# A change to a kernel

A Trainium2 kernel in raw Bass. Each change is traced through the code before it is run; then its result is given, and at the end why.

## The inputs

The reference program's inputs, by name, type and shape:

~~~text
x: float32 [16, 128, 256]
ctx_2048: float32 [16, 128, 256]
L0_attn_Wq: float32 [256, 256]
L0_attn_bq: float32 [256]
L0_attn_Wk: float32 [256, 256]
L0_attn_bk: float32 [256]
L0_attn_Wv: float32 [256, 256]
L0_attn_bv: float32 [256]
L0_attn_Wo: float32 [256, 256]
L0_attn_bo: float32 [256]
L0_attn_Wi: float32 [256, 1]
L0_attn_bi: float32 [1]
L0_xattn_ssm_kernel: float32 [16, 256]
L0_xattn_D: float32 [16]
L0_ffn_gate_w: float32 [16, 256]
L0_ffn_w1: bfloat16 [16, 176, 256]
L0_ffn_w2: bfloat16 [16, 256, 176]
L0_ffn_w3: bfloat16 [16, 176, 256]
L0_ffn_sw1: bfloat16 [352, 256]
L0_ffn_sw2: bfloat16 [256, 352]
L0_ffn_sw3: bfloat16 [352, 256]
~~~

## The kernel

This version passes the check below. Parts that the changes do not touch are left out, as marked.

~~~python
from contextlib import ExitStack
import concourse.bass as bass
from concourse import mybir
F32 = mybir.dt.float32
BF16 = mybir.dt.bfloat16
ALU = mybir.AluOpType
ACT = mybir.ActivationFunctionType
AX = mybir.AxisListType
P = 128
B, S, D = 16, 128, 256
C = D // P
NH, HD = 16, 16
KEEP = 32
GROUPS = NH // 4
# ... lines 15 to 17 left out
HEADS, HEAD = 16, 8
DIAG = HEAD // 2 + 1
WRAP = HEAD + DIAG - 1
BH = B // 2
E, TOP, I = 16, 2, 176
KI = I // 2
SI = 2 * I
SP_ = [(0, P), (P, P), (2 * P, SI - 2 * P)]
# ... lines 26 to 38 stand in the diff
        def ps(name, shape, dt=F32):
            return ctx.enter_context(nc.psum_tensor(name, shape, dt))
# ... lines 41 to 46 stand in the diff
        headmask = cst[:, C_HM:C_HM + 8]
        roomy = sb("roomy", [P, E * 2 * D])
        wq, wk, wv, wo = (roomy[:, k * C * D:(k + 1) * C * D].rearrange("p (c n) -> p c n", c=C) for k in range(4))
        colb = sb("colb", [P, 5])
        bqs = sb("bqs", [P, C])
        rowb = sb("rowb", [P, 3, D])
        xall = sb("xall", [P, B, D])
# ... lines 54 to 57 left out
        chosen = sb("chosen", [P, B])
# ... lines 59 to 75 stand in the diff
        attn = sb("attn", [P, D])
        attnT = sb("attnT", [P, C, S])
        res = [sb(f"res{j}", [P, D]) for j in range(2)]
# ... lines 79 to 91 left out
        kv = [room[:, j * C * NKV:(j + 1) * C * NKV].rearrange("p (c b d i) -> p c b d i", c=C, b=BH, d=DIAG)
# ... lines 93 to 99 stand in the diff
        x2r = [sb(f"x2r{j}", [P, D]) for j in range(2)]
# ... lines 101 to 112 left out
        w13s = sb("w13s", [P, C, E, 2 * I])
        w2s = roomy[0:KI, :].rearrange("p (e k n) -> p e k n", e=E, k=2)
        sw13s = sb("sw13s", [P, C, 2 * SI])
        sw2s = sb("sw2s", [P, 3, D])
# ... lines 117 to 122 stand in the diff
        bestix = sb("bestix", [P, B, 8], mybir.dt.uint32)
# ... lines 124 to 145 left out
        hid = [late(I) for j in range(2)]
# ... lines 147 to 154 stand in the diff
        rs3 = sb("rs3", [P, B])
        x2d = nc.dram_tensor("x2d", (B, S, D), F32).ap()
        x2Td = nc.dram_tensor("x2Td", (B, P, C, S), F32).ap()
        xsd = nc.dram_tensor("xsd", (NT * P, D), F32).ap()
        ysd = nc.dram_tensor("ysd", (NT * P, D), F32).ap()
# ... lines 160 to 171 stand in the diff
        p_back = p_o[:, 0:256]
        p_logit = p_8[:, 0:E]
        p_rank, p_sum = p_o[:, :], p_y[:, :]
        p_a, p_b = p_kv[:, 0:SI], p_q[:, :, :].rearrange("p c s -> p (c s)")[:, 0:SI]
        p_hT = p_s[:, 0:3 * S].rearrange("p (k s) -> p k s", k=3)
        p_z = p_t[:, 0:2, :].rearrange("p g s -> p (g s)")
        p_xs = p_x
# ... lines 179 to 187 stand in the diff
        xall_in = sem("xall_in")
        x_in = [sem(f"x_in{j}") for j in range(2)]
        imp_done = sem("imp_done")
        setup = sem("setup")
# ... lines 192 to 195 left out
        count_done = sem("count_done")
# ... lines 197 to 207 stand in the diff
        n_out = sem("n_out")
        z_ready = sem("z_ready")
        t_done = sem("t_done")
        p_ready = sem("p_ready")
        o_done = sem("o_done")
        attn_ready = sem("attn_ready")
        a_done = sem("a_done")
        aT_ready = sem("aT_ready")
        y_done = sem("y_done")
        xbo_ready = sem("xbo_ready")
        res_ready = sem("res_ready")
# ... lines 219 to 221 left out
        x1_ready = sem("x1_ready")
        out_sem = sem("out_sem")
        x1T_done = sem("x1T_done")
# ... lines 225 to 248 left out
        ffn_in = sem("ffn_in")
# ... lines 250 to 275 left out
        fin = sem("fin")
# ... lines 277 to 286 left out
        y_in = [sem(f"y_in{k}") for k in range(SLOTS)]
        x2_stored = [sem(f"x2_stored{j}") for j in range(2)]
        x_v = x.rearrange("b s d -> s b d")
        out_v = out.rearrange("b s d -> s b d")
# ... lines 291 to 299 stand in the diff
            if known(b):
                return ap[b]
            names = "pqrs"[:len(ap.shape) - 1]
            part = ap[(bass.ds(b, 1),) + (slice(None),) * (len(ap.shape) - 1)]
# ... lines 304 to 309 stand in the diff
                    step(h, f, h % 2)
# ... lines 311 to 314 left out
        def known(b):
            return isinstance(b, int)
# ... lines 317 to 340 stand in the diff
                    if h == 0:
# ... lines 342 to 345 left out
                sp.dma_start(ctxr[j][:, :, :, :], at(ctxd, h)).then_inc(head_in[j], 16)
                row = kerd[one(h), D - P + 1:D - P + 2]
                sp.dma_start(toe[j][:, :], bass.AP(row.tensor, row.offset, [[1, P], [1, 2 * P]])).then_inc(head_in[j], 16)
            steps(sp, load_head, n=HEADS, last=0)
            def load_x1(b, j):
# ... lines 351 to 354 left out
                sp.dma_start(x1s[j][:, :], at(x1d, b)).then_inc(x1_back[j], 16)
                if not (known(b) and b < 3):
                    store_x2(b - 3, 1 - j)
            def store_x2(b, j):
                sp.wait_ge(x2_ready, b + 1)
                sp.dma_start(at(x2d, b), x2r[j][:, :]).then_inc(x2_stored[j], 16)
                sp.wait_ge(x2T_ready, b + 1)
                sp.dma_start(at(x2Td, b), x2T[j][:, :, :]).then_inc(x2T_stored[j], 16)
# ... lines 363 to 369 left out
            def load_x2T(b, j):
# ... lines 371 to 374 left out
                sp.dma_start(x2T[j][:, :, :], at(x2Td, b)).then_inc(x2T_in[j], 16)
# ... lines 376 to 378 left out
            def load_tile(t, j):
# ... lines 380 to 383 left out
                sp.dma_start(xs[j][:, :], at(xs_v, t)).then_inc(xs_in[j], 16)
                if not (known(t) and t < 3):
                    store_tile(t - 3, 1 - j)
            def store_tile(t, j):
                sp.wait_ge(ys_ready, t + 1)
                sp.dma_start(at(ys_v, t), ys[j][:, :]).then_inc(ys_stored[j], 16)
# ... lines 390 to 392 left out
            for k in range(0, B, SLOTS):
                sp.wait_ge(out_ready, k + SLOTS)
                sp.dma_start(out_v[:, k:k + SLOTS, :], x2all[:, k:k + SLOTS, :]).then_inc(out_stored, 16)
# ... lines 396 to 440 stand in the diff
                for c in range(C):
# ... lines 442 to 502 stand in the diff
                pe.wait_ge(kv_made, u + 1)
# ... lines 504 to 506 left out
                pe.matmul(p_conv[f][0], toe[j][:, 0:P], k[0], start=True, stop=True)
# ... lines 508 to 514 stand in the diff
            def route(b, j):
# ... lines 516 to 545 left out
            pe.matmul(p_sum, cst[:, C_ONES:C_ONES + P], hot[:, :, :].rearrange("p n e -> p e n"), start=True, stop=True).then_inc(rank_done, 1)
# ... lines 547 to 613 left out
            def tile(t, j):
                more = not (known(t) and t == NT - 1)
# ... lines 616 to 623 left out
        def _(v):
            done = [0]
            def chain(ins):
# ... lines 627 to 648 stand in the diff
            v.wait_ge(impT_done, 1)
            chain(v.tensor_copy(impT[:, 0, :], p_y[0:B, 0:P]))
# ... lines 651 to 655 left out
            v.tensor_copy(chosen[:, :], p_s[:, 0:B]).then_inc(maskT_copied, 1)
            v.wait_ge(maskT_copied, 1)
            v.wait_ge(count_done, 1)
            chain(v.tensor_tensor(place[:, :], chosen[:, :], p_o[:, 0:B], ALU.mult))
# ... lines 660 to 737 stand in the diff
                u = h * 2 + f
# ... lines 739 to 753 left out
            def sums(h, f, j):
                for c in range(C):
                    dst = conv[:, f * BH:(f + 1) * BH, c, h * HEAD:(h + 1) * HEAD] if known(h) else \
# ... lines 757 to 762 left out
            last.then_inc(setup, 1)
            v.wait_ge(setup, 4)
            v.wait_ge(x1q_ready, B)
            def step(h, f, j):
                products(h, f, j)
                if f == 1:
                    sums(h, 0, j)
                elif not (known(h) and h == 0):
                    sums(h - 1, 1, 1 - j)
# ... lines 772 to 774 left out
            def second(b, j):
# ... lines 776 to 779 left out
                v.tensor_tensor(res2[j][:, :], p_back, x1s[j][:, :], ALU.add).then_inc(res2_ready, 1)
# ... lines 781 to 788 left out
            def x2(b, j):
# ... lines 790 to 792 left out
                v.tensor_scalar(x2r[j][:, :], res2[j][:, :], mv[j][:, 0:1], rstd[j][:, 0:1], ALU.subtract,
                                ALU.mult).then_inc(x2_ready, 1)
# ... lines 795 to 855 left out
            v.tensor_tensor(wts[:, :, :], sg[:, :, :],
                            sgsum[:, :].rearrange("p (b o) -> p b o", o=1).to_broadcast([P, B, TOP]),
                            ALU.mult).then_inc(wts_ready, 1)
            v.wait_ge(x2all_in, 16)
            def shared_h(b, j):
                v.wait_ge(ssil_ready, b + 1)
                v.tensor_tensor(sh[:, :], ssil[:, :], p_b, ALU.mult).then_inc(sh_ready, 1)
            def shared_z(b, j):
                v.wait_ge(z_done, b + 1)
                v.tensor_tensor(z0[:, one(b), :].rearrange("p o d -> p (o d)"), p_z,
                                x2all[:, one(b), :].rearrange("p o d -> p (o d)"), ALU.add).then_inc(z0_ready, 1)
# ... lines 867 to 872 left out
            def hidden(t, j):
                v.wait_ge(sil_ready, t + 1)
                v.tensor_tensor(hid[j][:, :], sil[j][:, :], p_ab[j][:, I:2 * I], ALU.mult).then_inc(hid_ready, 1)
# ... lines 876 to 888 left out
            def four(k, f):
                for b in range(k, k + SLOTS):
                    f(b).then_inc(fin, 1)
# ... lines 892 to 901 stand in the diff
                for b in range(k, k + SLOTS):
                    last = v.bn_aggr(mv3[:, b, :], st3[:, b, :])
                last.then_inc(mv3_ready, 1)
                v.wait_ge(rs3_ready, k // SLOTS + 1)
                for b in range(k, k + SLOTS):
                    v.tensor_scalar(x2all[:, b, :], z0[:, b, :], mv3[:, b, 0:1], rs3[:, b:b + 1], ALU.subtract,
                                    ALU.mult).then_inc(out_ready, 1)
# ... lines 909 to 952 stand in the diff
                    a.wait_ge(back_done, b - 1)
                if known(b):
                    a.copy(convr[j][:, :, :], conv[:, b, :, :]).then_inc(convr_ready, 1)
                else:
                    a.copy(convr[j][:, :, :], conv[:, bass.ds(b, 1), :, :].rearrange("p o c s -> p (o c) s")).then_inc(convr_ready, 1)
                if not (known(b) and b < 2):
                    x2T_copy(b - 2, j)
            def x2T_copy(b, j):
# ... lines 961 to 963 left out
                a.copy(x2T[j][:, :, :], p_x[:, :, :]).then_inc(x2T_ready, 1)
# ... lines 965 to 968 left out
            a.activation(sg[:, :, :], best[:, :, 0:TOP], ACT.Sigmoid).then_inc(sg_ready, 1)
# ... lines 970 to 972 left out
            def shared_hT(b, j):
                a.wait_ge(shT_done, b + 1)
                a.copy(shT[:, 0:2, :], p_hT[:, 0:2, :])
                a.copy(shT[0:SP_[2][1], 2, :], p_hT[0:SP_[2][1], 2, :]).then_inc(shT_ready, 1)
# ... lines 977 to 982 left out
            def xsT_copy(t, j):
                a.wait_ge(xsT_done, t + 1)
                a.copy(xsT[j][:, :, :], p_xs[:, :, :]).then_inc(xsT_ready, 1)
# ... lines 986 to 988 left out
            def hidT_copy(t, j):
                a.wait_ge(hidT_done, t + 1)
                a.copy(hidT[j][:, :, :], p_hid).then_inc(hidT_ready, 1)
            xsT_copy(0, 0)
            silu(0, 0)
            def tile(t, j):
                more = not (known(t) and t == NT - 1)
# ... lines 996 to 1002 left out
        def _(g):
            g.memset(kerp[:, :], 0.0).then_inc(ker_zero, 1)
            g.wait_ge(ker_zero, 1)
            g.dma_start(kerp[:, D:2 * D], ker).then_inc(ker_in, 16)
            g.dma_start(skipc[:, :], skip).then_inc(ker_in, 16)
            g.wait_ge(ker_in, 32)
            g.tensor_tensor(kerp[:, D:D + 1], kerp[:, D:D + 1], skipc[:, :], ALU.add).then_inc(ker_sum, 1)
            g.wait_ge(ker_sum, 1)
            g.dma_start(kerd, kerp[:, :]).then_inc(ker_out, 16)
            g.memset(zeros[:, :], 0.0).then_inc(zero_ready, 1)
            g.wait_ge(zero_ready, 1)
            g.dma_start(xsd.rearrange("(p t) d -> p t d", p=P),
                        zeros[:, :].rearrange("p (o d) -> p o d", o=1).to_broadcast([P, NT, D])).then_inc(xsd_zeroed, 16)
            g.dma_start(gw[:, :, :], gate).then_inc(ffn_in, 16)
            g.dma_start(w13s[:, :, :, :], w13).then_inc(ffn_in, 16)
# ... lines 1018 to 1036 stand in the diff
                g.wait_ge(head_in[j], 32 + 32 * (h // 2) if known(h) else (h - j) * 16 + 32)
                if not (known(h) and h < 1):
                    g.wait_ge(conv_done, u - 1)
                for c in range(C):
                    k = ctxr[j][:, c, f * BH:(f + 1) * BH, 0:HEAD]
                    a0 = bass.AP(k.tensor, k.offset, [list(k.ap[0]), [WRAP, BH], [0, DIAG], [1, HEAD]])
                    a1 = bass.AP(k.tensor, k.offset, [list(k.ap[0]), [WRAP, BH], [1, DIAG], [1, HEAD]])
# ... lines 1044 to 1047 left out
            g.dma_start(w2s, w2).then_inc(w2_in, 16)
            def norm2(b, j):
                g.wait_ge(mv2_ready, b + 1)
                g.tensor_tensor(vare[:, :], mv[j][:, 1:2], half[:, 0:1], ALU.add).then_inc(pool, 1)
# ... lines 1052 to 1054 left out
            def norm3(k):
                r = slice(k * SLOTS, (k + 1) * SLOTS)
                g.wait_ge(mv3_ready, k + 1)
                g.tensor_tensor(ve3[:, r], mv3[:, r, 1], half[:, 0:1].to_broadcast([P, SLOTS]), ALU.add
                                ).then_inc(ve3_ready, 1)
                g.wait_ge(ve3_ready, k + 1)
                g.tensor_tensor(rs3[:, r], ve3[:, r], half[:, 1:2].to_broadcast([P, SLOTS]), ALU.pow
                                ).then_inc(rs3_ready, 1)
# ... lines 1063 to 1065 left out
            for n in range(NB):
                g.indirect_dma_start(xsd, bass.IndirectOffsetOnAxis(pos[:, n:n + 1], 0), x2all[:, n // TOP, :], None
                                     ).then_inc(scattered, 16)
# ... lines 1069 to 1083 stand in the diff
    i = np.arange(P)
    t[:, C_ID:C_ID + P] = np.eye(P)
    t[:, C_TRI:C_TRI + P] = i[:, None] <= i[None, :]
# ... lines 1087 to 1099 stand in the diff
    from concourse.bass_utils import run_bass_kernel_spmd
    nc = bacc.Bacc("TRN2", target_bir_lowering=False, num_devices=1)
    a = {k: np.asarray(v) for k, v in inputs.items()}
    x = a["x"]
# ... lines 1104 to 1109 stand in the diff
        ).transpose(1, 4, 3, 0, 2)),
        "ker": a["L0_xattn_ssm_kernel"],
# ... lines 1112 to 1132 left out
~~~

## The check

Each version is built for the chip and then run in the instruction-level simulator with its race detector on. The run must end, and the outputs must be finite and agree with the reference within bounds. A version can fail by a data race, a semaphore race, a deadlock, NaN or inf, wrong values, a read of memory that it has not written, or a refusal by the build. The simulator fills memory that was never written with NaN and refuses most reads of bytes that still belong to an earlier tile. The race detector takes semaphore waits and drains, with what follows from them, as order. Queue order serves between TensorE's matmuls and transposes, except in the row-tile case below; on another engine it does not order a compute instruction's write after an earlier compute instruction's read, whatever the distance. It also counts as data races, when nothing orders them, two engines on one PSUM bank and 32-partition quadrant, reads included; two matmuls from different row tiles of one tiling mode into one bank and quadrant; and two Pool instructions in which different Q7 cores both read or both write the same 16 partitions, the cores being counted from each operand's start partition. A wait on an engine's compute instruction covers its earlier compute instructions. Most reads of SBUF or PSUM bytes last written under another tensor's name are refused, padding included.

## Change 1, to the kernel above

~~~diff
--- before.py
+++ after.py
@@ -26,13 +26,12 @@
 NB = B * TOP
 NT = NB + E - 1
 ROWS = DIAG + 2 * 3
-C_ID, C_TRI, C_IOTA, C_HM, C_ONES, C_E = 0, 128, 256, 288, 296, 424
-C_STRI = C_E + GROUPS * P
+C_ID, C_TRI, C_IOTA, C_HM, C_ONES, C_STRI = 0, 128, 256, 288, 296, 424
 C_N = C_STRI + P
 C_M = C_N + 64
 C_NEW = C_M + 16
 C_W = C_NEW + E * NB
-def decoder_layer(nc, x, xT, ctxd, ker, skip, Wq, Wk, Wv, Wo, cols, rows, consts, gate, w13, w2, sw13, sw2, out):
+def decoder_layer(nc, x, constb, xT, ctxd, ker, skip, Wq, Wk, Wv, Wo, cols, rows, consts, gate, w13, w2, sw13, sw2, out):
     with ExitStack() as ctx:
         def sb(name, shape, dt=F32):
             return ctx.enter_context(nc.sbuf_tensor(name, shape, dt))
@@ -41,6 +40,9 @@
         def sem(name):
             return ctx.enter_context(nc.semaphore(name))
         cst = sb("cst", [P, C_W])
+        cstb = sb("cstb", [P, P + GROUPS * P], BF16)
+        identb = cstb[:, 0:P]
+        headrow = cstb[0:2 * NH, P:P + GROUPS * P]
         ident = cst[:, C_ID:C_ID + P]
         tri = cst[:, C_TRI:C_TRI + P]
         iota = cst[:, C_IOTA:C_IOTA + KEEP]
@@ -59,17 +61,15 @@
         place = sb("place", [P, B])
         pick = sb("pick", [P, B, KEEP])
         half = sb("half", [P, 2])
-        xr = [sb(f"xr{j}", [P, D]) for j in range(2)]
         xTr = [sb(f"xTr{j}", [P, C, S]) for j in range(2)]
         xbo = [sb(f"xbo{j}", [P, D]) for j in range(2)]
-        xsel = sb("xsel", [P, C, KEEP])
         qT = [sb(f"qT{j}", [P, C, S]) for j in range(2)]
         kbd = [sb(f"kbd{j}", [P, C, 8, KEEP]) for j in range(2)]
-        vbd = [sb(f"vbd{j}", [P, GROUPS, 4, HD + 1]) for j in range(2)]
+        neg2 = [sb(f"neg2{j}", [P, 2, NH], BF16) for j in range(2)]
         negm = [sb(f"negm{j}", [P, NH]) for j in range(2)]
         zero_e = [sb(f"zero_e{j}", [P, NH]) for j in range(2)]
         mx = sb("mx", [P, NH])
-        negT = sb("negT", [NH, S])
+        negT = sb("negT", [2 * NH, S], BF16)
         probs = sb("probs", [P, GROUPS, S])
         den = sb("den", [P, NH])
         rec = sb("rec", [P, NH])
@@ -93,7 +93,12 @@
               for j in range(2)]
         prod = [[room[:, 2 * C * NKV + (j * C + c) * NPR:2 * C * NKV + (j * C + c + 1) * NPR].rearrange(
             "p (b s i) -> p b s i", b=BH, s=ROWS) for c in range(C)] for j in range(2)]
-        conv = sb("conv", [P, B, C, S])
+        VBN = B * NH * (HD + 1)
+        shared_room = sb("shared_room", [P, VBN + 2 * C * B * KEEP])
+        vbd = shared_room[:, 0:VBN].rearrange("p (b g r d) -> p b g r d", b=B, g=GROUPS, r=4)
+        xsel = shared_room[:, VBN:VBN + C * B * KEEP].rearrange("p (c n) -> p c n", c=C)
+        keyT = shared_room[:, VBN + C * B * KEEP:VBN + 2 * C * B * KEEP].rearrange("p (c n) -> p c n", c=C)
+        conv = shared_room[:, 0:B * D].rearrange("p (b c s) -> p b c s", b=B, c=C)
         convr = [sb(f"convr{j}", [P, C, S]) for j in range(2)]
         x1s = [sb(f"x1s{j}", [P, D]) for j in range(2)]
         res2 = [sb(f"res2{j}", [P, D]) for j in range(2)]
@@ -117,6 +122,7 @@
         zeros = sb("zeros", [P, D])
         x2T = [sb(f"x2T{j}", [P, C, S]) for j in range(2)]
         x2all = xall
+        junk = w13s[:, :, :, :].rearrange("p c e n -> p (c e n)")[:, 0:B * D].rearrange("p (b d) -> p b d", b=B)
         z0 = conv[:, :, :, :].rearrange("p b c s -> p b (c s)")
         logit = sb("logit", [P, B, E])
         best = sb("best", [P, B, 8])
@@ -147,8 +153,8 @@
         hidT = [late(2, P)[0:KI] for j in range(2)]
         ys = [late(D) for j in range(2)]
         SLOTS = 4
-        yg = [sb(f"yg{k}", [P, TOP, D]) for k in range(SLOTS - 1)]
-        yg.append(pick[:, :, :].rearrange("p b k -> p (b k)").rearrange("p (t d) -> p t d", t=TOP))
+        yg = w13s[:, :, :, :].rearrange("p c e n -> p (c e n)")[:, 0:B * TOP * D].rearrange(
+            "p (b t d) -> p b t d", b=B, t=TOP)
         st3 = sb("st3", [P, B, 6])
         mv3 = sb("mv3", [P, B, 2])
         ve3 = sb("ve3", [P, B])
@@ -160,12 +166,15 @@
         kerd = nc.dram_tensor("kerd", (HEADS, 2 * D), F32).ap()
         x1d = nc.dram_tensor("x1d", (B, S, D), F32).ap()
         p_kv = ps("p_kv", [P, 512])
-        p_q = ps("p_q", [P, C, 256])
-        p_s = ps("p_s", [P, 512])
+        p_qs = ps("p_qs", [P, 2, 512])
+        p_q = p_qs[:, 0, :].rearrange("p (c s) -> p c s", c=C)
+        p_s = p_qs[:, 1, :]
+        p_valq = p_qs[:, :, :].rearrange("p a (c s) -> p (a c) s", c=C)
         p_t = ps("p_t", [P, GROUPS, S])
         p_o = ps("p_o", [P, 512])
         p_y = ps("p_y", [P, 512])
-        p_x = ps("p_x", [P, C, S])
+        p_x2 = ps("p_x2", [P, 512])
+        p_x = p_x2[:, 0:C * S].rearrange("p (c s) -> p c s", c=C)
         p_8 = ps("p_8", [P, 512])
         p_conv = [[p_kv[:, 0:320], p_q[:, :, :].rearrange("p c s -> p (c s)")[:, 0:320]],
                   [p_s[:, 0:320], p_8[:, 0:320]]]
@@ -179,9 +188,10 @@
         p_ab = [p_kv[:, 0:SI], p_q[:, :, :].rearrange("p c s -> p (c s)")[:, 0:SI]]
         p_hid = p_s[0:KI, 0:2 * P].rearrange("p (k s) -> p k s", k=2)
         p_ye = p_t[:, 0:2, :].rearrange("p g s -> p (g s)")
-        g_v = p_kv[:, 0:C * KEEP].rearrange("p (c k) -> p c k", c=C)
-        k_v = p_kv[:, 64:64 + C * KEEP].rearrange("p (c k) -> p c k", c=C)
-        v_v = p_kv[:, 128:128 + GROUPS * HD].rearrange("p (g d) -> p g d", g=GROUPS)
+        p_sel = [p_kv[:, :], p_8[:, :]]
+        p_key = [p_t[:, :, :].rearrange("p g s -> p (g s)"), p_x2[:, :]]
+        p_val = [p_valq[:, 0:2, :], p_valq[:, 2:4, :]]
+        p_neg = p_s[0:2 * NH, 0:S // 2].bitcast(BF16)
         o_v = p_o[:, 0:NH * (HD + 1)].rearrange("p (g r d) -> p g r d", g=GROUPS, r=4)
         cst_in = sem("cst_in")
         w_in = sem("w_in")
@@ -197,11 +207,15 @@
         pick_done = sem("pick_done")
         dve = sem("dve")
         gathered = sem("gathered")
+        xsel_out = sem("xsel_out")
+        key_done = sem("key_done")
+        key_out = sem("key_out")
+        val_done = sem("val_done")
+        val_out = sem("val_out")
+        kbd_ready = sem("kbd_ready")
+        neg2_ready = sem("neg2_ready")
         q_done = sem("q_done")
         q_out = sem("q_out")
-        xsel_ready = sem("xsel_ready")
-        kv_done = sem("kv_done")
-        kv_out = sem("kv_out")
         s_done = sem("s_done")
         negm_ready = sem("negm_ready")
         n_done = sem("n_done")
@@ -291,9 +305,10 @@
         def steps(eng, step, n=B, first=2, last=2):
             for b in range(first):
                 step(b, b % 2)
+            assert (n - first - last) % 2 == 0
             with eng.Fori(0, (n - first - last) // 2) as i:
-                for j in range(2):
-                    step(i * 2 + (first + j), j)
+                for k in range(2):
+                    step(i * 2 + (first + k), (first + k) % 2)
             for b in range(n - last, n):
                 step(b, b % 2)
         def at(ap, b):
@@ -304,6 +319,10 @@
             return part.rearrange(f"o {' '.join(names)} -> (o {names[0]}) {' '.join(names[1:])}")
         def one(b):
             return slice(b, b + 1) if known(b) else bass.ds(b, 1)
+        def place_values(copy, n, r):
+            src = p_valq[n * KEEP:(n + 1) * KEEP, :, :].rearrange("p n (g r d) -> p n g r d", g=GROUPS, r=4)[:, :, :, r]
+            dst = vbd[r * KEEP:(r + 1) * KEEP, :, :, r, 0:HD].rearrange("p (n q) g d -> p q n g d", q=4)[:, n]
+            return copy(dst, src)
         def head_steps(eng, step, fresh=2):
             for h in range(2):
                 for f in range(2):
@@ -317,24 +336,25 @@
         block = ctx.enter_context(nc.Block())
         @block.sync
         def _(sp):
+            for q in range(4):
+                sp.dma_start(xall[:, q * 4:q * 4 + 4, :], x_v[:, q * 4:q * 4 + 4, :]).then_inc(xall_in, 16)
             sp.dma_start(cst[:, :], consts).then_inc(cst_in, 16)
+            sp.dma_start(cstb[:, :], constb).then_inc(cst_in, 16)
             sp.dma_start(rowb[:, :, :], rows.rearrange("(o a) d -> o a d", o=1).to_broadcast([P, 3, D])).then_inc(cst_in, 16)
             sp.dma_start(colb[:, :], cols).then_inc(cst_in, 16)
-            sp.dma_start(xall[:, :, :], x_v).then_inc(xall_in, 16)
             for w, a in ((wq, Wq), (wk, Wk), (wv, Wv), (wo, Wo)):
                 sp.dma_start(w[:, :, :], a.rearrange("(c p) n -> p c n", p=P)).then_inc(w_in, 16)
             def load(b, j):
                 if not (known(b) and b < 2):
-                    sp.wait_ge(res_ready, b - 1)
-                sp.dma_start(xr[j][:, :], at(x, b)).then_inc(x_in[j], 16)
+                    sp.wait_ge(q_done, b - 1)
                 sp.dma_start(xTr[j][:, :, :], at(xT, b)).then_inc(x_in[j], 16)
-                if not (known(b) and b < 3):
-                    store(b - 3, 1 - j)
+                if not (known(b) and b < 5):
+                    store(b - 5, 1 - j)
             def store(b, j):
                 sp.wait_ge(x1_ready, b + 1)
                 sp.dma_start(at(x1d, b), x1r[j][:, :]).then_inc(x1_stored[j], 16)
-            steps(sp, load, first=4)
-            for b in range(B - 3, B):
+            steps(sp, load, first=5, last=1)
+            for b in range(B - 5, B):
                 store(b, b % 2)
             def load_head(h, j):
                 if known(h) and h < 2:
@@ -396,45 +416,48 @@
             sp.wait_ge(out_stored, 16 * (B // SLOTS))
         @block.tensor
         def _(pe):
-            pe.wait_ge(cst_in, 48)
+            pe.wait_ge(cst_in, 64)
             pe.wait_ge(imp_done, 1)
             pe.transpose(p_y[0:B, 0:P], imp[:, :], ident).then_inc(impT_done, 1)
             pe.wait_ge(mask_done, 1)
             pe.transpose(p_s[:, 0:B], chosenT[:, :], cst[0:B, C_ID:C_ID + B]).then_inc(maskT_done, 1)
             pe.wait_ge(maskT_copied, 1)
             pe.matmul(p_o[:, 0:B], tri, chosen[:, :], start=True, stop=True).then_inc(count_done, 1)
-            pe.wait_ge(w_in, 64)
-            pe.wait_ge(pick_done, 1)
             pe.wait_ge(setup, 3)
-            def p1(b, j):
-                pe.wait_ge(x_in[j], 32 + 32 * (b // 2) if known(b) else (b - j) * 16 + 32)
-                if not (known(b) and b < 1):
-                    pe.wait_ge(kv_out, b)
+            pe.wait_ge(w_in, 16)
+            def queries(b, j):
+                pe.wait_ge(x_in[j], 16 + 16 * (b // 2) if known(b) else (b - j) * 8 + 16)
+                if not (known(b) and b < 1):
                     pe.wait_ge(q_out, b)
-                for c in range(C):
-                    last = pe.matmul(g_v[:, c, :], xr[j][:, c * P:(c + 1) * P],
-                                     pick[:, b, :] if known(b) else pick[:, bass.ds(b, 1), :].rearrange("p o k -> p (o k)"),
-                                     start=True, stop=True)
-                last.then_inc(gathered, 1)
                 for m in range(C):
                     for c in range(C):
                         last = pe.matmul(p_q[:, m, 0:S], wq[:, c, m * P:(m + 1) * P], xTr[j][:, c, :],
                                          start=(c == 0), stop=(c == C - 1))
                 last.then_inc(q_done, 1)
-            def p2(b, j):
-                pe.wait_ge(xsel_ready, b + 1)
-                for m in range(C):
-                    for c in range(C):
-                        pe.matmul(k_v[:, m, :], wk[:, c, m * P:(m + 1) * P], xsel[:, c, :],
-                                  start=(c == 0), stop=(c == C - 1))
-                for r in range(4):
-                    for c in range(C):
-                        last = pe.matmul(v_v[32 * r:32 * r + 32, :, :], xsel[:, c, :],
-                                         wv[:, c, :].rearrange("p (g r d) -> p r g d", g=GROUPS, r=4)[:, r],
-                                         start=(c == 0), stop=(c == C - 1))
-                last.then_inc(kv_done, 1)
-            def p3(b, j):
-                pe.wait_ge(kv_out, b + 1)
+            pe.wait_ge(pick_done, 1)
+            for c in range(C):
+                for b in range(B):
+                    last = pe.matmul(p_sel[c][:, b * KEEP:(b + 1) * KEEP], xall[:, b, c * P:(c + 1) * P],
+                                     pick[:, b, :], start=True, stop=True)
+                last.then_inc(gathered, 1)
+            pe.wait_ge(w_in, 64)
+            pe.wait_ge(xsel_out, C)
+            for m in range(C):
+                for c in range(C):
+                    last = pe.matmul(p_key[m], wk[:, c, m * P:(m + 1) * P], xsel[:, c, :],
+                                     start=(c == 0), stop=(c == C - 1))
+            last.then_inc(key_done, 1)
+            for n in range(B // 4):
+                o = p_val[n // 2][:, n % 2, :]
+                for c in range(C):
+                    pe.matmul(o, xsel[:, c, n * P:(n + 1) * P], wv[:, c, :], start=(c == 0), stop=False)
+                last = pe.matmul(o, cst[0:1, C_ONES:C_ONES + P], rowb[0:1, 2, :], start=False, stop=True)
+            last.then_inc(val_done, 1)
+            pe.wait_ge(val_out, 2)
+            queries(0, 0)
+            queries(1, 1)
+            def scores(b, j):
+                pe.wait_ge(kbd_ready, b + 1)
                 pe.wait_ge(q_out, b + 1)
                 if not (known(b) and b < 1):
                     pe.wait_ge(n_out, b)
@@ -442,61 +465,68 @@
                     last = pe.matmul(p_s[:, c * 256:(c + 1) * 256], qT[j][:, c, :], kbd[j][:, c, :, :],
                                      start=True, stop=True)
                 last.then_inc(s_done, 1)
-            def p4(b, j):
-                pe.wait_ge(negm_ready, b + 1)
-                pe.transpose(p_s[0:NH, 0:S], negm[j][:, :], ident).then_inc(n_done, 1)
-            def p5(b, j):
+            def turn_max(b, j):
+                pe.wait_ge(neg2_ready, b + 1)
+                pe.transpose(p_neg, neg2[j][:, :, :].rearrange("p t h -> p (t h)"), identb).then_inc(n_done, 1)
+            def scores_T(b, j):
                 pe.wait_ge(n_out, b + 1)
+                if not (known(b) and b < 1):
+                    pe.wait_ge(p_ready, b)
                 for g in range(GROUPS):
                     pe.matmul(p_t[:, g, :], kbd[j][:, g // 2, (g % 2) * 4:(g % 2) * 4 + 4, :], qT[j][:, g // 2, :],
                               start=True, stop=False)
-                    last = pe.matmul(p_t[:, g, :], cst[0:NH, C_E + g * P:C_E + (g + 1) * P], negT[:, :],
+                    last = pe.matmul(p_t[:, g, :], headrow[:, g * P:(g + 1) * P], negT[:, :],
                                      start=False, stop=True)
                 last.then_inc(t_done, 1)
-            def p6(b, j):
+            def weigh(b, j):
                 pe.wait_ge(p_ready, b + 1)
                 for g in range(GROUPS):
-                    last = pe.matmul(o_v[:, g, :, :], probs[:, g, :], vbd[j][:, g, :, :], start=True, stop=True)
+                    last = pe.matmul(o_v[:, g, :, :], probs[:, g, :],
+                                     vbd[:, one(b), g, :, :].rearrange("p o r d -> p (o r) d"), start=True, stop=True)
                 last.then_inc(o_done, 1)
-            def p7(b, j):
+            def turn_attn(b, j):
                 pe.wait_ge(attn_ready, b + 1)
                 if not (known(b) and b < 1):
                     pe.wait_ge(res_ready, b)
                 for c in range(C):
                     last = pe.transpose(p_y[:, c * P:(c + 1) * P], attn[:, c * P:(c + 1) * P], ident)
                 last.then_inc(a_done, 1)
-            def p8(b, j):
+            def project(b, j):
                 pe.wait_ge(aT_ready, b + 1)
                 for c in range(C):
                     last = pe.matmul(p_y[:, 256:512], attnT[:, c, :], wo[:, c, :], start=(c == 0), stop=(c == C - 1))
                 last.then_inc(y_done, 1)
-            for f in (p1, p2, p3, p4):
-                f(0, 0)
-            def p9(b, j):
+            def turn_x1(b, j):
                 pe.wait_ge(x1_ready, b + 1)
                 if not (known(b) and b < 1):
                     pe.wait_ge(x1q_ready, b)
                 for c in range(C):
                     last = pe.transpose(p_x[:, c, :], x1r[j][:, c * P:(c + 1) * P], ident)
                 last.then_inc(x1T_done, 1)
+            scores(0, 0)
+            queries(2, 0)
+            turn_max(0, 0)
+            scores_T(0, 0)
+            scores(1, 1)
             def step(b, j):
-                more = not (known(b) and b == B - 1)
-                p5(b, j)
-                if more:
-                    p1(b + 1, 1 - j)
-                p6(b, j)
-                if more:
-                    p2(b + 1, 1 - j)
-                p7(b, j)
-                if more:
-                    p3(b + 1, 1 - j)
-                p8(b, j)
-                if more:
-                    p4(b + 1, 1 - j)
-                if not (known(b) and b < 1):
-                    p9(b - 1, 1 - j)
-            steps(pe, step)
-            p9(B - 1, 1)
+                def has(d):
+                    return not known(b) or b + d < B
+                if has(1):
+                    turn_max(b + 1, 1 - j)
+                weigh(b, j)
+                if has(1):
+                    scores_T(b + 1, 1 - j)
+                turn_attn(b, j)
+                if has(2):
+                    scores(b + 2, j)
+                project(b, j)
+                if has(3):
+                    queries(b + 3, 1 - j)
+                if not (known(b) and b < 2):
+                    turn_x1(b - 2, j)
+            steps(pe, step, first=3, last=3)
+            turn_x1(B - 2, 0)
+            turn_x1(B - 1, 1)
             def convolve(h, f, j):
                 u = h * 2 + f
                 pe.wait_ge(head_in[j], 32 + 32 * (h // 2) if known(h) else (h - j) * 16 + 32)
@@ -508,7 +538,6 @@
                 pe.matmul(p_conv[f][1], toe[j][:, P:2 * P], k[0], start=True, stop=False)
                 pe.matmul(p_conv[f][1], toe[j][:, 0:P], k[1], start=False, stop=True).then_inc(conv_done, 1)
             pe.wait_ge(q_out, B)
-            pe.wait_ge(negm_ready, B)
             pe.wait_ge(n_out, B)
             head_steps(pe, convolve)
             pe.wait_ge(ffn_in, 16 * 4)
@@ -627,22 +656,17 @@
                 ins.then_inc(dve, 1)
                 done[0] += 1
                 v.wait_ge(dve, done[0])
-            for j in range(2):
-                last = v.memset(vbd[j][:, :, :, :], 0.0)
-            last.then_inc(dve, 1)
-            done[0] += 1
-            v.wait_ge(dve, done[0])
-            for j in range(2):
-                for r in range(4):
-                    last = v.memset(vbd[j][32 * r:32 * r + 32, :, r, HD:HD + 1], 1.0)
-            last.then_inc(setup, 1)
+            v.memset(vbd[:, :, :, :, :], 0.0).then_inc(setup, 1)
+            v.wait_ge(setup, 1)
+            for r in range(4):
+                v.memset(vbd[32 * r:32 * r + 32, :, :, r, HD:HD + 1], 1.0)
             v.memset(half[:, 0:1], EPS)
             v.memset(half[:, 1:2], -0.5).then_inc(setup, 1)
-            v.wait_ge(cst_in, 48)
-            v.wait_ge(xall_in, 16)
+            v.wait_ge(cst_in, 64)
+            v.wait_ge(xall_in, 64)
             v.tensor_scalar(bqs[:, :], colb[:, 0:C], SCALE, None, ALU.mult).then_inc(setup, 1)
             for b in range(B):
-                last = v.tensor_tensor_reduce(z0[:, b, :], xall[:, b, :], rowb[:, 0, :], 1.0, 0.0, ALU.mult, ALU.add,
+                last = v.tensor_tensor_reduce(junk[:, b, :], xall[:, b, :], rowb[:, 0, :], 1.0, 0.0, ALU.mult, ALU.add,
                                               imp[:, b:b + 1])
             chain(last)
             v.tensor_scalar(imp[:, :], imp[:, :], colb[:, 4:5], None, ALU.add).then_inc(imp_done, 1)
@@ -660,78 +684,72 @@
             v.tensor_tensor(pick[:, :, :], iota.rearrange("p (o k) -> p o k", o=1).to_broadcast([P, B, KEEP]),
                             place[:, :].rearrange("p (b o) -> p b o", o=1).to_broadcast([P, B, KEEP]),
                             ALU.is_equal).then_inc(pick_done, 1)
+            v.wait_ge(gathered, 1)
+            v.tensor_copy(xsel[:, 0, :], p_sel[0]).then_inc(xsel_out, 1)
+            v.wait_ge(val_done, 1)
+            for n in range(4):
+                for r in (0, 1):
+                    last = place_values(v.tensor_copy, n, r)
+            last.then_inc(val_out, 1)
             links = done[0]
-            def link(ins, b, n):
-                ins.then_inc(dve, 1)
-                return ins
-            def d1(b, j):
-                v.wait_ge(gathered, b + 1)
-                v.tensor_copy(xsel[:, :, :], g_v).then_inc(xsel_ready, 1)
-            def d2(b, j):
-                v.wait_ge(kv_done, b + 1)
-                for c in range(C):
-                    v.scalar_tensor_tensor(out=kbd[j][:, c, :, :],
-                                           in0=k_v[:, c, :].rearrange("p (o k) -> p o k", o=1).to_broadcast([P, 8, KEEP]),
-                                           scalar=colb[:, C + c:C + c + 1],
-                                           in1=headmask.rearrange("p (h o) -> p h o", o=1).to_broadcast([P, 8, KEEP]),
-                                           op0=ALU.add, op1=ALU.mult)
-                for r in range(4):
-                    q = slice(32 * r, 32 * r + 32)
-                    last = v.tensor_tensor(vbd[j][q, :, r, 0:HD], v_v[q, :, :],
-                                           rowb[q, 2, :].rearrange("p (g r d) -> p r g d", g=GROUPS, r=4)[:, r],
-                                           ALU.add)
-                last.then_inc(kv_out, 1)
-            def d3(b, j):
+            def chain_at(b, n):
+                if known(b) and b == B - 1:
+                    return links + 6 + 6 * b - 3 + n
+                return b * 6 + (links + 6 + n)
+            def chase(b, j, n):
                 v.wait_ge(s_done, b + 1)
+                if not (known(b) and b < 1):
+                    v.wait_ge(neg2_ready, b)
                 v.tensor_reduce(mx[:, :], p_s[:, :].rearrange("p (h k) -> p h k", k=KEEP), AX.X, ALU.max,
                                 negate=True).then_inc(dve, 1)
-                v.wait_ge(dve, links + (1 if known(b) and b == 0 else CH * b))
-                v.tensor_scalar(negm[j][:, :], mx[:, :], 0.0, None, ALU.min).then_inc(negm_ready, 1)
-            def d6(b, j):
+                v.wait_ge(dve, n(1))
+                v.tensor_scalar(neg2[j][:, 0, :], mx[:, :], 0.0, None, ALU.min).then_inc(dve, 1)
+                v.wait_ge(dve, n(2))
+                v.scalar_tensor_tensor(out=neg2[j][:, 1, :], in0=mx[:, :], scalar=0.0, in1=neg2[j][:, 0, :],
+                                       op0=ALU.min, op1=ALU.subtract).then_inc(dve, 1)
+                v.wait_ge(dve, n(3))
+                v.tensor_tensor(negm[j][:, :], neg2[j][:, 0, :], neg2[j][:, 1, :], ALU.add).then_inc(neg2_ready, 1)
+            def normalise(b, j):
                 v.wait_ge(z_ready, b + 1)
                 v.wait_ge(o_done, b + 1)
                 ov = o_v.rearrange("p g r d -> p (g r) d")
                 v.scalar_tensor_tensor(out=den[:, :], in0=zero_e[j][:, :], scalar=float(S - KEEP),
                                        in1=ov[:, :, HD], op0=ALU.mult, op1=ALU.add).then_inc(dve, 1)
-                v.wait_ge(dve, links + 2 + CH * b)
+                v.wait_ge(dve, chain_at(b, 1))
                 v.reciprocal(rec[:, :], den[:, :]).then_inc(dve, 1)
-                v.wait_ge(dve, links + 3 + CH * b)
+                v.wait_ge(dve, chain_at(b, 2))
                 v.tensor_tensor(attn[:, :].rearrange("p (h d) -> p h d", d=HD), ov[:, :, 0:HD],
                                 rec[:, :].rearrange("p (h o) -> p h o", o=1).to_broadcast([P, NH, HD]),
                                 ALU.mult).then_inc(attn_ready, 1)
-            def d8(b, j):
-                more = not (known(b) and b == B - 1)
+            def layer1(b, j):
+                last3 = known(b) and b >= B - 2
                 v.wait_ge(xbo_ready, b + 1)
                 v.wait_ge(y_done, b + 1)
+                if not (known(b) and b < 2):
+                    v.wait_ge(x1_ready, b - 1)
                 v.tensor_tensor(res[j][:, :], p_y[:, 256:512], xbo[j][:, :], ALU.add).then_inc(res_ready, 1)
                 v.wait_ge(res_ready, b + 1)
                 v.bn_stats(stats[:, :], res[j][:, :]).then_inc(dve, 1)
-                n = 4 + (1 if more else 0)
-                v.wait_ge(dve, links + n + CH * b)
+                v.wait_ge(dve, chain_at(b, 3 if last3 else 6))
                 if not (known(b) and b == 0):
-                    d9(b - 1, 1 - j)
+                    x1_out(b - 1, 1 - j)
                 v.bn_aggr(mv[j][:, :], stats[:, :]).then_inc(mv_ready, 1)
-            def d9(b, j):
+            def x1_out(b, j):
                 v.wait_ge(rstd_ready, b + 1)
                 if not (known(b) and b < 2):
                     v.wait_ge(x1_stored[j], (b - j) * 8)
+                    v.wait_ge(x1T_done, b - 1)
                 v.tensor_scalar(x1r[j][:, :], res[j][:, :], mv[j][:, 0:1], rstd[j][:, 0:1], ALU.subtract,
                                 ALU.mult).then_inc(x1_ready, 1)
-            CH = 4
-            d1(0, 0)
-            d2(0, 0)
-            d3(0, 0)
+            for b in range(2):
+                chase(b, b, lambda n: links + 3 * b + n)
             def step(b, j):
-                more = not (known(b) and b == B - 1)
-                if more:
-                    d1(b + 1, 1 - j)
-                d6(b, j)
-                if more:
-                    d2(b + 1, 1 - j)
-                    d3(b + 1, 1 - j)
-                d8(b, j)
-            steps(v, step)
-            d9(B - 1, 1)
+                normalise(b, j)
+                if not known(b) or b + 2 < B:
+                    chase(b + 2, j, lambda n: chain_at(b, 2 + n))
+                layer1(b, j)
+            steps(v, step, first=3, last=3)
+            x1_out(B - 1, 1)
             def window(ap, n):
                 return bass.AP(ap.tensor, ap.offset, [list(ap.ap[0]), [WRAP, BH], [1, n], [1, HEAD]])
             def products(h, f, j):
@@ -892,10 +910,9 @@
                     m[0] += 1
                 v.wait_ge(fin, m[0])
             for k in range(0, B, SLOTS):
-                for s_ in range(SLOTS):
-                    v.wait_ge(y_in[s_], 32 * (k // SLOTS + 1))
+                v.wait_ge(y_in[k // SLOTS], 16 * SLOTS * TOP)
                 for i in range(TOP):
-                    four(k, lambda b: v.scalar_tensor_tensor(out=z0[:, b, :], in0=yg[b - k][:, i, :],
+                    four(k, lambda b: v.scalar_tensor_tensor(out=z0[:, b, :], in0=yg[:, b, i, :],
                                                              scalar=wts[:, b, i:i + 1], in1=z0[:, b, :],
                                                              op0=ALU.mult, op1=ALU.add))
                 four(k, lambda b: v.bn_stats(st3[:, b, :], z0[:, b, :]))
@@ -909,44 +926,70 @@
         @block.scalar
         def _(a):
             a.wait_ge(setup, 3)
-            def a1(b, j):
+            a.wait_ge(gathered, C)
+            a.copy(xsel[:, 1, :], p_sel[1]).then_inc(xsel_out, 1)
+            a.wait_ge(key_done, 1)
+            for m in range(C):
+                last = a.activation(keyT[:, m, :], p_key[m], ACT.Identity, bias=colb[:, C + m:C + m + 1])
+            last.then_inc(key_out, 1)
+            a.wait_ge(val_done, 1)
+            for n in range(4):
+                for r in (2, 3):
+                    last = place_values(a.copy, n, r)
+            last.then_inc(val_out, 1)
+            def queries_out(b, j):
                 a.wait_ge(q_done, b + 1)
+                if not (known(b) and b < 2):
+                    a.wait_ge(t_done, b - 1)
                 for c in range(C):
                     last = a.activation(qT[j][:, c, :], p_q[:, c, 0:S], ACT.Identity, bias=bqs[:, c:c + 1], scale=SCALE)
                 last.then_inc(q_out, 1)
-            def a4(b, j):
+            def max_out(b, j):
                 a.wait_ge(n_done, b + 1)
-                a.copy(negT[:, :], p_s[0:NH, 0:S]).then_inc(n_out, 1)
+                if not (known(b) and b < 1):
+                    a.wait_ge(t_done, b)
+                a.copy(negT[:, :], p_neg).then_inc(n_out, 1)
+                if not (known(b) and b < 4):
+                    x1q_copy(b - 4)
                 a.activation(zero_e[j][:, :], negm[j][:, :], ACT.Exp).then_inc(z_ready, 1)
-            def a5(b, j):
+            def exps(b, j):
                 a.wait_ge(t_done, b + 1)
-                if not (known(b) and b < 2):
-                    a.wait_ge(x1T_done, b - 1)
+                if not (known(b) and b < 1):
+                    a.wait_ge(o_done, b)
                 a.activation(probs[:, :, :], p_t[:, :, :], ACT.Exp).then_inc(p_ready, 1)
-                if not (known(b) and b < 2):
-                    a9(b - 2)
-            def a9(b):
+            def attn_out(b, j):
+                a.wait_ge(a_done, b + 1)
+                a.copy(attnT[:, :, :], p_y[:, 0:256].rearrange("p (c s) -> p c s", c=C)).then_inc(aT_ready, 1)
+            def x1q_copy(b):
                 for lo, n in ((0, HEAD), (HEAD, WRAP - HEAD)):
                     last = a.copy(x1q[:, :, :, one(b), lo:lo + n].rearrange("p h c o i -> p c h (o i)"),
                                   p_x[:, :, :].rearrange("p c (h i) -> p c h i", i=HEAD)[:, :, :, 0:n])
                 last.then_inc(x1q_ready, 1)
-            def a7(b, j):
-                a.wait_ge(a_done, b + 1)
-                a.copy(attnT[:, :, :], p_y[:, 0:256].rearrange("p (c s) -> p c s", c=C)).then_inc(aT_ready, 1)
-            a1(0, 0)
-            a4(0, 0)
+            queries_out(0, 0)
+            queries_out(1, 1)
+            max_out(0, 0)
+            exps(0, 0)
+            queries_out(2, 0)
             def step(b, j):
-                more = not (known(b) and b == B - 1)
-                a5(b, j)
-                if more:
-                    a1(b + 1, 1 - j)
-                a7(b, j)
-                if more:
-                    a4(b + 1, 1 - j)
-            steps(a, step)
+                def has(d):
+                    return not known(b) or b + d < B
+                if not (known(b) and b < 3):
+                    a.wait_ge(x1T_done, b - 2)
+                if has(1):
+                    max_out(b + 1, 1 - j)
+                elif not (known(b) and b < 3):
+                    x1q_copy(b - 3)
+                if has(1):
+                    exps(b + 1, 1 - j)
+                attn_out(b, j)
+                if has(3):
+                    queries_out(b + 3, 1 - j)
+            steps(a, step, first=3, last=3)
+            a.wait_ge(x1T_done, B - 2)
+            x1q_copy(B - 3)
             for b in (B - 2, B - 1):
                 a.wait_ge(x1T_done, b + 1)
-                a9(b)
+                x1q_copy(b)
             a.wait_ge(sum_done, 2 * HEADS)
             def fetch(b, j):
                 if not (known(b) and b < 2):
@@ -1018,19 +1061,44 @@
             g.dma_start(sw13s[:, :, :], sw13).then_inc(ffn_in, 16)
             g.dma_start(sw2s[:, :, :], sw2).then_inc(ffn_in, 16)
             g.wait_ge(setup, 3)
-            def step(b, j):
-                g.wait_ge(x_in[j], 32 + 32 * (b // 2) if known(b) else (b - j) * 16 + 32)
-                if not (known(b) and b < 2):
-                    g.wait_ge(res_ready, b - 1)
-                g.tensor_tensor(xbo[j][:, :], xr[j][:, :], rowb[:, 1, :], ALU.add).then_inc(xbo_ready, 1)
-                if not (known(b) and b < 1):
-                    norm(b - 1, 1 - j)
+            def blocks(b, j):
+                g.tensor_tensor(kbd[j][:, :, :, :],
+                                keyT[:, :, b * KEEP:(b + 1) * KEEP].rearrange("p c (o k) -> p c o k", o=1)
+                                .to_broadcast([P, C, 8, KEEP]) if known(b) else
+                                keyT[:, :, bass.ds(b * KEEP, KEEP)].rearrange("p c (o k) -> p c o k", o=1)
+                                .to_broadcast([P, C, 8, KEEP]),
+                                headmask.rearrange("p (c h k) -> p c h k", c=1, k=1).to_broadcast([P, C, 8, KEEP]),
+                                ALU.mult).then_inc(kbd_ready, 1)
+            def residual(b, j):
+                g.tensor_tensor(xbo[j][:, :], xall[:, one(b), :].rearrange("p o d -> p (o d)"), rowb[:, 1, :],
+                                ALU.add).then_inc(xbo_ready, 1)
             def norm(b, j):
                 g.wait_ge(mv_ready, b + 1)
                 g.tensor_tensor(vare[:, :], mv[j][:, 1:2], half[:, 0:1], ALU.add).then_inc(pool, 1)
                 g.wait_ge(pool, b + 1)
                 g.tensor_tensor(rstd[j][:, :], vare[:, :], half[:, 1:2], ALU.pow).then_inc(rstd_ready, 1)
-            steps(g, step)
+            g.wait_ge(xall_in, 64)
+            g.wait_ge(cst_in, 64)
+            residual(0, 0)
+            residual(1, 1)
+            g.wait_ge(key_out, 1)
+            blocks(0, 0)
+            blocks(1, 1)
+            g.wait_ge(t_done, 1)
+            blocks(2, 0)
+            def step(b, j):
+                if not (known(b) and b < 1):
+                    if not known(b) or b + 3 < B:
+                        g.wait_ge(t_done, b + 2)
+                    g.wait_ge(res_ready, b)
+                    norm(b - 1, 1 - j)
+                else:
+                    g.wait_ge(t_done, 2)
+                if not known(b) or b + 3 < B:
+                    blocks(b + 3, 1 - j)
+                if not (known(b) and (b < 1 or b + 1 >= B)):
+                    residual(b + 1, 1 - j)
+            steps(g, step, first=3, last=3)
             norm(B - 1, 1)
             def multiply(h, f, j):
                 u = h * 2 + f
@@ -1069,15 +1137,12 @@
             for j in range(2):
                 g.wait_ge(ys_stored[j], 16 * ((NT + 1 - j) // 2))
             for b in range(B):
-                if b >= SLOTS:
-                    g.wait_ge(fin, b // SLOTS * 3 * SLOTS - SLOTS)
                 for i in range(TOP):
-                    g.indirect_dma_start(yg[b % SLOTS][:, i, :], None, ysd,
+                    g.indirect_dma_start(yg[:, b, i, :], None, ysd,
                                          bass.IndirectOffsetOnAxis(pos[:, b * TOP + i:b * TOP + i + 1], 0)
-                                         ).then_inc(y_in[b % SLOTS], 16)
-                if b % SLOTS == SLOTS - 1 and b > SLOTS:
-                    norm3(b // SLOTS - 1)
-            norm3(B // SLOTS - 1)
+                                         ).then_inc(y_in[b // SLOTS], 16)
+            for k in range(B // SLOTS):
+                norm3(k)
 def tables():
     import numpy as np
     t = np.zeros((P, C_W), np.float32)
@@ -1087,13 +1152,19 @@
     t[:, C_IOTA:C_IOTA + KEEP] = np.arange(1, KEEP + 1)
     t[:, C_HM:C_HM + 8] = i[:, None] // HD == np.arange(8)[None, :]
     t[:, C_ONES:C_ONES + P] = 1.0
-    e = np.arange(GROUPS * P)
     t[:, C_STRI:C_STRI + P] = i[:, None] < i[None, :]
     t[:, C_N:C_N + 64] = np.arange(64)
     t[:, C_M:C_M + 16] = np.arange(16) * P
     t[:, C_NEW:C_NEW + E * NB] = np.arange(E * NB) % NB != 0
-    t[0:NH, C_E:C_E + GROUPS * P] = np.arange(NH)[:, None] == (e // P * 4 + e % P // KEEP)[None, :]
     return t
+def tables_bf16():
+    import ml_dtypes
+    import numpy as np
+    t = np.zeros((P, P + GROUPS * P), np.float32)
+    t[:, 0:P] = np.eye(P)
+    n = np.arange(GROUPS * P)
+    t[0:2 * NH, P:] = np.arange(2 * NH)[:, None] % NH == (n // P * 4 + n % P // KEEP)[None, :]
+    return t.astype(ml_dtypes.bfloat16)
 def kernel(**inputs):
     import numpy as np
     import concourse.bacc as bacc
@@ -1104,6 +1175,7 @@
     bq, bk, bi = a["L0_attn_bq"], a["L0_attn_bk"], a["L0_attn_bi"]
     arrays = {
         "x": x,
+        "constb": tables_bf16(),
         "xT": np.ascontiguousarray(x.reshape(B, S, C, P).transpose(0, 3, 2, 1)),
         "ctx": np.ascontiguousarray(np.take(
             a["ctx_2048"].reshape(B, HEADS, HEAD, C, P)[:, :, :, :, ::-1], np.arange(WRAP) % HEAD, axis=2
~~~

### Trace

**Step 1. The diff by hunk.**
- Constants: `C_E` goes; a new DRAM input `constb`.
- `cstb` (bf16 identity and `headrow`) is added.
- `xr` and the per-slot `vbd` go; `neg2` and a bf16 `negT` come.
- `shared_room` holds `vbd`, `xsel` and `keyT`, with `conv` overlaid at its front.
- `junk` and `yg` become views of `w13s`.
- PSUM: `p_qs` spans two banks with views `p_q`, `p_s` and `p_valq`; `p_x2` is a full bank; `p_sel`, `p_key`, `p_val` and `p_neg` are views.
- Semaphores: `xsel_out`, `key_done`, `key_out`, `val_done`, `val_out`, `kbd_ready` and `neg2_ready` replace older ones.
- `steps` gains a parity assert and a parity-correct `j`; `place_values` is new.
- SP: `xall` loads in four pieces; stores lag by five.
- PE, DVE, ACT and Pool: selection, keys and values are made for all batches up front, and the attention pipeline is re-staged.
- Tail: all `yg` gathers are issued at once; host tables follow.

**Step 2. Shapes and space.** `VBN` = 16·16·17 = 4352, and the two 1024-float parts bring `shared_room` to 6400 floats, 25600 bytes, against 16384 before. That adds 9216 bytes, `cstb` 1280 and `neg2` 128. Removed are `xr` 2048, `xsel` 256, the old `vbd` 2176, `C_E` 2048 and three `yg` tiles 6144. Usage falls. PSUM is `p_kv` 1, `p_qs` 2, `p_t` 1, `p_o` 1, `p_y` 1, `p_x2` 1, `p_8` 1: eight banks.

**Step 3. Loop parities.** `steps(sp, load, first=5, last=1)` leaves 10 trips; `first=3, last=3` also leaves 10. Batch i·2+3 gets `(3+0)%2` = 1, which is right.

**Step 4. The new home of `junk`: is its write ordered with the load of `w13s`?** DVE writes
`v.tensor_tensor_reduce(junk[:, b, :], xall[:, b, :], ...)`
for b = 0 to 15, covering the first 4096 of the 2·16·352 = 11264 floats per partition of `w13s`. DVE starts this after `v.wait_ge(cst_in, 64)` and `v.wait_ge(xall_in, 64)`.

Pool issues `g.dma_start(w13s[:, :, :, :], w13).then_inc(ffn_in, 16)`. The waits ahead of it are `ker_zero`, `ker_in` 16·2, `ker_sum` and `zero_ready`, all met by Pool's own work. `g.wait_ge(setup, 3)` comes after the DMA, and even `setup` 3 is raised by the `bqs` instruction before the reductions. DVE holds no wait on `ffn_in` there. Pool never waits on `imp_done` or `pick_done` before this load.

The two writes to the same bytes are therefore unordered. In the removed code the scratch went to `z0`, in `conv`, which no early DMA writes. If the DMA lands first, DVE also overwrites weights. This is a data race on every schedule.

**Step 5. Values out of PSUM: do DVE and ACT share a bank?** `place_values` reads `p_valq[n * KEEP:(n + 1) * KEEP, :, :]`, which is quadrant n of both banks of `p_qs`. DVE runs n = 0..3 with r = 0, 1 after `v.wait_ge(val_done, 1)`. ACT runs n = 0..3 with r = 2, 3 after `a.wait_ge(val_done, 1)`. Both read quadrant 0 of both banks at n = 0, then the same quadrants in the same order.

`val_out` is raised by each engine only at its end, and PE alone waits for it. Nothing separates the two engines. The Trainium skill's PSUM page says that two different engines on one bank and quadrant collide, ScalarE-read with VectorE-read included. The check counts it as a race. This is a second unordered pair, independent of step 4.

The indexing itself is sound: token block n holds batches 4n+q at partitions 32q, and the destination `"p (n q) g d -> p q n g d"` at `[:, n]` picks batches 4·block+n.

**Step 6. Does the build refuse an operand first?** `p_neg` is `p_s[0:32, 0:64]` bitcast to bf16, [32, 128]. `neg2` flattened is [128, 32] bf16 with a bf16 identity, so the transpose keeps its input dtype; the unit step and even run length satisfy the pairing rule of the PSUM page. The value bias matmul takes K = 1 from partition 0 of `cst` and `rowb`, both fp32. `p_key` takes 512 columns, one bank. Pool's `blocks` reads and writes SBUF only: `keyT`, `headmask`, `kbd`. No refusal appears.

**Step 7. Can the run stall before those places?** `setup` reaches 3 after `bqs`; `gathered` reaches 2 from PE after `pick_done`; `xsel_out` reaches 2 from DVE and ACT; `key_done` and `val_done` follow, then `val_out` 2. No cycle stands in the prologue.

First trips: `queries(0)`, `queries(1)` after `q_out` 1, `scores(0)` after `kbd_ready` 1, `queries(2)` with `x_in[0]` 32, released by `q_done` 1. `turn_max(0)` needs `neg2_ready` 1 from `chase(0)`. Step 0 needs `neg2_ready` 2, given by the second prologue `chase` after `scores(1)`. `blocks(3)` needs `t_done` 2, given by `scores_T(1)` in step 0. The chain advances.

**Step 8. DVE's chain counts.** Prologue `chase` raises `dve` 3 each, reaching links+6. Batch 0: `normalise` gives 7 and 8, `chase(2)` 9 to 11, `bn_stats` 12, matching `chain_at(b, 6)`. For b = 14, no chase: base links+90, counts 1, 2, then 3. For b = 15 the base is links+93, which the `-3` gives. These agree.

**Step 9. The tail.** `yg` takes 16·2·256 = 8192 floats of `w13s`; each `y_in[k]` receives 8 gathers, 128, equal to `16 * SLOTS * TOP`. The gathers follow waits on `ys_stored`, so the expert matmuls that read `w13s` are finished.

**Step 10. Weighing.** Two unordered pairs stand. The `junk` writes against the `w13s` load come earliest and hold on any schedule, since no semaphore joins Pool's load with DVE's reductions. The shared reads of `p_valq` come next. No refusal or earlier stall was found. The forecast is a data race.

Verdict before the run: it fails with a data race (chance of passing: 3 in 100).

### Result

The version failed with a data race.

~~~text
RaceCondition: Single-core race (core 0)
WRITE(w13s) without proper synchronization with prior op WRITE(w13s) that updates ffn_in to 32, but this WRITE only waited on ffn_in >= 0. The prior op is SDMA packets on SWDGE queue 0 (qPoolDynamic) engines 0,1,2,3,4,5,6,7,8,9,10,11,12,13,14,15 (#5 on engine 0).
Prior Instruction I-2722 :  PL DMACopy out=[dt.float32@w13s_set:[[11264, 128], [1, 11264]]] in=[dt.bfloat16@in_w13_dram_set:[[11264, 128], [1, 11264]]] queue=qPoolDynamic mode=Copy oob_is_err=True cce_op=AluOpType.bypass single_packet=False ant_dge_precooked=False  update:S[ffn_in]+=16
Current Instruction I-1417 : DVE TENSOR_TENSOR_REDUCE out=[dt.float32@w13s_set:[[11264, 128], [1, 256]], dt.float32@imp_set:[[16, 128], [1, 1]]] in=[dt.float32@xall_set:[[4096, 128], [1, 256]], dt.float32@rowb_set:[[768, 128], [1, 256]], 0, 1] isa_opcode=174 verify=True op_name=TENSOR_TENSOR_REDUCE rd1_en=True subdim=0 shape=CustomDveShape.TTSS imm2=0.0 row=1 perf_max=0 stateful=False 
~~~

## Trying a fix

Step 4 found this: I-1417 is the DVE write of `junk`, I-2722 Pool's `w13s` load, the one raising `ffn_in` to 32. The load must wait on `imp_done`, which follows every scratch write and spares the weights. Step 5's `p_valq` pair needs ordering too.

~~~diff
--- before.py
+++ after.py
@@ -934,4 +934,5 @@
             last.then_inc(key_out, 1)
             a.wait_ge(val_done, 1)
+            a.wait_ge(val_out, 1)
             for n in range(4):
                 for r in (2, 3):
@@ -1058,4 +1059,5 @@
                         zeros[:, :].rearrange("p (o d) -> p o d", o=1).to_broadcast([P, NT, D])).then_inc(xsd_zeroed, 16)
             g.dma_start(gw[:, :, :], gate).then_inc(ffn_in, 16)
+            g.wait_ge(imp_done, 1)
             g.dma_start(w13s[:, :, :, :], w13).then_inc(ffn_in, 16)
             g.dma_start(sw13s[:, :, :], sw13).then_inc(ffn_in, 16)
~~~

`imp_done` follows the sixteen reductions, and DVE needs only SP's loads to reach it, so Pool cannot stall there. At `val_out` 1 only DVE can have raised the count, so ACT reads `p_valq` after DVE's last copy, and PE still waits for 2. No count or space total changes. The re-staged attention loop balances when recounted; the remaining risk lies in a fault hidden behind the first, perhaps through left-out lines. Chance of passing: 77 in 100.

The patched version failed with a semaphore race.

~~~text
SemaphoreRace: PE (I-389) waits for semaphore $101 w_in >= 16, which can be met by SP (I-60) (incremented it to 16) and also by SP (I-63) (incremented it to 64): on hardware the wait may pass after either.
~~~

### A second try, on top of the first

The `w13s` message is gone, so the first cause holds; a second fault that it hid now shows. SP issues four loads, `Wq`, `Wk`, `Wv` and `Wo`, each adding 16 to `w_in`, with no wait between them. PE's new `pe.wait_ge(w_in, 16)` before `queries` (I-389) is meant to count only the first, I-60, which brings 16. Each DMA adds its 16 in parts from several engines, and nothing orders those engines, so increments of later loads up to I-63, which brings 64, can fill the count while part of `wq` is missing. Those increments are ordered neither after the wait nor after the first load's. The wait must count all four loads, as the later `pe.wait_ge(w_in, 64)` does; a semaphore for `wq` alone would need another declaration.

~~~diff
--- before.py
+++ after.py
@@ -425,5 +425,5 @@
             pe.matmul(p_o[:, 0:B], tri, chosen[:, :], start=True, stop=True).then_inc(count_done, 1)
             pe.wait_ge(setup, 3)
-            pe.wait_ge(w_in, 16)
+            pe.wait_ge(w_in, 64)
             def queries(b, j):
                 pe.wait_ge(x_in[j], 16 + 16 * (b // 2) if known(b) else (b - j) * 8 + 16)
~~~

With 64 no increment of `w_in` stays outside the wait, and SP issues all four loads before anything that depends on PE, so no stall arises. Of the other printed waits over parallel loads, `cst_in` 64, `xall_in` 64 and each `y_in` 128 already count their full totals. `gathered` 1 is raised by PE alone, in order. What remains is a fault in the re-staged loops or in left-out lines. Chance of passing: 77 in 100.

The patched version passed the check.

The passing run confirms the three added or raised waits together, none alone; no chip ran it. The second cause reads "while part of `wq` is missing", but `queries(0, 0)` follows the later `pe.wait_ge(w_in, 64)`, so `wq` was already guarded. Dropping the first wait would do. Raising it holds selection back until all weights land, and the ACT wait gives up the overlap of the value copies; the `imp_done` wait cures.

## Why change 1 failed

The deciding rule comes from the check: a compute engine's write and a DMA's write of the same bytes need an order by semaphore waits or drains, or by what follows from them. Before the change the scratch was `z0`, a view of `conv`, which the load of `w13s` does not touch.

A chip would be exposed: the engines are independent, and if a reduction lands after the load, products replace weights that the expert matmuls read. How often that would happen is not run.

The second run showed a semaphore race. A wait on DMAs that share a semaphore is safe from the increment of a DMA that it did not count only when that increment is ordered after the wait or after the counted ones. The Trainium skill's page on DMA says that two DMAs in flight on one semaphore can fill the count together. Before the change the only printed wait on `w_in` asked for 64, all four loads. That wait still stands before `queries(0, 0)`, the first use of `wq`, and nothing between the two waits reads a weight. So the printed code shows a wait that proves nothing, but no early read of `wq`.

The trace in hindsight. The forecast was right for the first run. Step 4 decided it.

Step 3 is false in "leaves 10 trips": ten batches remain, and `Fori(0, (n - first - last) // 2)` runs 5 trips of two.

Step 10 weighs two pairs and misses a third fault, the semaphore race on `pe.wait_ge(w_in, 16)`, which the next run reported. Step 7 passes over that wait as well.

Step 5's pair reached no message. The first try ordered it before any run could report it, so it rests on the code and on the check's rule for two engines on one bank and quadrant. Step 9's claim that the expert matmuls are finished rests on left-out lines, since those matmuls are not printed.

To carry over. When a change moves scratch output into a tensor that another queue loads early, look for a wait that joins the last scratch write to that load; where several loads in flight together share a semaphore, a wait for part of their total does not say which load landed; where two engines drain one PSUM bank together, split the work so that they never share a bank and quadrant at once, or put a wait between them.
